# A change to a kernel

A Trainium2 kernel in raw Bass. Each change is traced through the code before it is run; then its result is given, and at the end why.

## The inputs

From the reference program:

~~~python
kernel_name = 'mk_hybrid_d1_jaxref_r8_f8b460'
~~~

The reference program's inputs, by name, type and shape:

~~~text
L0_attn_a_x: float32 [4, 1024, 128]
L0_attn_a_Wqkv: float32 [128, 384]
L0_attn_a_bqkv: float32 [384]
L0_attn_a_Wout: float32 [128, 128]
L0_attn_a_bout: float32 [128]
L0_attn_b_W_qkv: float32 [128, 384]
L0_attn_b_b_qkv: float32 [384]
L0_attn_b_W_out: float32 [128, 128]
L0_attn_b_b_out: float32 [128]
L0_ffn_w_gate: int32 [384, 128]
L0_ffn_w_up: int32 [384, 128]
L0_ffn_w_down: int32 [128, 384]
~~~

## The kernel

This version passes the check below. Parts that the changes do not touch are left out, as marked.

~~~python
# ... lines 1 to 3 stand in the diff
from concourse.alu_op_type import AluOpType as ALU
ACT = mybir.ActivationFunctionType
F32 = mybir.dt.float32
BF16 = mybir.dt.bfloat16
I32 = mybir.dt.int32
AX_X = mybir.AxisListType.X
P = 128
B, S, E, H = 4, 1024, 128, 16
HD = E // H
HIDDEN = 384
FB = HIDDEN // P
EPS = 1e-5
DEQUANT = 1.0 / 127.0
# ... lines 17 to 22 stand in the diff
CHUNKS = B * S // CHUNK
KB = S // P
HG = 4
GROUPS = H // HG
WINDOWS = B * GROUPS
PARTS = 3
PD = PARTS * HD
TERMS = PARTS * PD
SHIFT_ROW = 96
SHIFT_PARTS = 2
VH = HD + 1
VW = KB * HG * VH
VPAD = 32 - VH
BUFS = 3
RING = 3
# ... lines 38 to 44 stand in the diff
        for f in range(2):
            for j in range(KB):
                c0 = max(0, j * P - f * CHUNK) if causal else 0
                if c0 < CHUNK:
# ... lines 49 to 52 left out
        stream = []
        for f in range(2):
            for qb in range(TPC):
                for c in range(HG):
                    width = (TPC * f + qb + 1) * P if causal else S
                    for kh in range(2):
                        w = min(width - kh * CHUNK, CHUNK)
# ... lines 60 to 66 stand in the diff
        total_c, total_s = sum(x[4] for _, x in jobs), sum(slots)
        placed, k, done_c, done_s = [], 0, 0, 0
        for w in slots:
            done_s += w
            slot = []
# ... lines 72 to 79 left out
        for i, (dw, s) in enumerate(self.turn_steps):
            if (dw, s) == (0, self.half_end[0] + 2):
                self.turn_ends[i].append((0, "norm", 0))
            if (dw, s) == (1, 1):
                self.turn_ends[i].append((0, "norm", 1))
# ... lines 85 to 106 stand in the diff
    out_tiles = out.rearrange("b (t p) e -> p (b t) e", p=P)
    KPARTS = 2 * PARTS - 1
    STORES = (PARTS + KPARTS) * SEM_DMA
    LOADS = 3 * PARTS * SEM_DMA
    q_parts = nc.dram_tensor("q_parts", [WINDOWS, HG, PD, S], BF16, kind="Internal").ap()
    k_parts = nc.dram_tensor("k_parts", [WINDOWS, HG, KPARTS * HD, S], BF16, kind="Internal").ap()
    with ExitStack() as ctx:
        def sb(name, shape, dt):
            return ctx.enter_context(nc.sbuf_tensor(name, shape, dt))
        def sem(name):
            return ctx.enter_context(nc.semaphore(name))
        psum = ctx.enter_context(nc.psum_tensor("psum", [P, 8, CHUNK], F32))
# ... lines 119 to 122 left out
        xn = sb("xn", [P, 2, TPC, E], F32)
# ... lines 124 to 131 left out
        qop = sb("qop", [P, BUFS, 2, HG, CHUNK], BF16)
        kop = sb("kop", [P, BUFS, HG, S], BF16)
        probs = sb("probs", [P, PROBS, 2, CHUNK], F32)
# ... lines 135 to 137 left out
        zeros = sb("zeros", [P, HG * TPC], F32)
        shift = sb("shift", [P, 2, SHIFT_PARTS, HG * TPC], BF16)
# ... lines 140 to 147 left out
        wqkv = sb("wqkv", [P, 2, 3, E], F32)
        wout = sb("wout", [P, 2, E], F32)
        bias_row = sb("bias_row", [1, 2, 4, E], F32)
        bqk = sb("bqk", [P, 2, 2], F32)
        bvo = sb("bvo", [P, 2, 2, E], F32)
        early = probs[:].rearrange("p u h q -> p (u h q)")
        wsize = 3 * FB * P
        wint = early[:, 0:wsize].bitcast(I32).rearrange("p (k c d) -> p k c d", k=3, c=FB)
        wflt = early[:, wsize:2 * wsize].rearrange("p (k c d) -> p k c d", k=3, c=FB)
        wqkv_raw = early[:, 2 * wsize:2 * wsize + 6 * E].rearrange("p (l n) -> p l n", l=2)
        bias_raw = early[0:1, 2 * wsize + 6 * E:2 * wsize + 12 * E].rearrange("p (l n) -> p l n", l=2)
        wffn = sb("wffn", [P, 3, FB, P], F32)
        ident = sb("ident", [P, P], F32)
        ident_bf = sb("ident_bf", [P, P], BF16)
# ... lines 162 to 173 stand in the diff
        moment_steps = [sem(f"moment_steps{k}") for k in range(2)]
        var_ready = [sem(f"var_ready{k}") for k in range(2)]
        rstd_ready = [sem(f"rstd_ready{k}") for k in range(2)]
        xn_ready = [sem(f"xn_ready{k}") for k in range(2)]
        xt_psum = [sem(f"xt_psum{k}") for k in range(2)]
        xt_ready = [sem(f"xt_ready{k}") for k in range(2)]
# ... lines 180 to 184 left out
        v_ready = sem("v_ready")
        parts_stored = [sem(f"parts_stored{p}") for p in range(2)]
# ... lines 187 to 196 left out
        scores_ready = sem("scores_ready")
        probs_ready = sem("probs_ready")
        sums_done = sem("sums_done")
# ... lines 200 to 206 left out
        x_mid = sem("x_mid")
# ... lines 208 to 213 left out
        def wait(eng, s, value):
            if isinstance(value, int) and value <= 0:
                return
            eng.wait_ge(s, value)
# ... lines 218 to 222 left out
        def pipeline(eng, body, first=0):
# ... lines 224 to 228 left out
            for n in range(CHUNKS - 2, CHUNKS):
                body(n, n % 2, n)
        def stages(layer, m):
            return m + 2 < CHUNKS, 0 <= m + 1 < CHUNKS, m >= 0, m >= 0 and layer == 0
# ... lines 233 to 261 stand in the diff
                    rows = slice(s * PD, (s + 1) * PD)
                    for f in range(2):
                        src = q_parts[bass.ds(w, 1), :, :, f * CHUNK:(f + 1) * CHUNK]
                        sp.dma_start(qop[rows, buf, f], src.rearrange("o h r t -> r (o h) t")).then_inc(operands_loaded[buf], SEM_DMA)
# ... lines 266 to 286 stand in the diff
                        load_operands(w + 2, (buf + 2) % BUFS)
                    unit = unit_base + plan.units_before
                    for end in ends:
# ... lines 290 to 298 left out
            for c in range(CHUNKS):
                sp.wait_ge(x_new, CHUNKS + c + 1)
                sp.dma_start(out_tiles[:, c * TPC:(c + 1) * TPC, :], x[:, c * TPC:(c + 1) * TPC, :]).then_inc(stored, SEM_DMA)
            sp.wait_ge(stored, CHUNKS * SEM_DMA)
        @block.gpsimd
        def _(pool):
            nc.gpsimd.memset(ident[:], 0.0).then_inc(zeroed, 1)
            nc.gpsimd.memset(mask[:], 0.0).then_inc(zeroed, 1)
            nc.gpsimd.memset(key_mask[:], 0.0).then_inc(zeroed, 1)
            nc.gpsimd.memset(ones[:], 1.0)
            nc.gpsimd.memset(power[:], -0.5)
            nc.gpsimd.memset(zeros[:], 0.0)
            pool.wait_ge(zeroed, 3)
            nc.gpsimd.affine_select(out=ident[:], in_=ident[:], compare_op=ALU.not_equal, fill=1.0, base=0,
                                    pattern=[[-1, P]], channel_multiplier=1).then_inc(zeroed, 1)
            nc.gpsimd.affine_select(out=mask[:, CHUNK - P:], in_=mask[:, CHUNK - P:], compare_op=ALU.is_ge, fill=MASKED, base=0,
                                    pattern=[[-1, P]], channel_multiplier=1)
            nc.gpsimd.affine_select(out=key_mask[:], in_=key_mask[:], compare_op=ALU.is_ge, fill=MASKED, base=0,
                                    pattern=[[1, P]], channel_multiplier=-1)
            pool.wait_ge(zeroed, 4)
            nc.gpsimd.tensor_copy(ident_bf[:], ident[:]).then_inc(consts_ready, 1)
            def inverse_deviation(k, at, count):
                pool.wait_ge(var_ready[k], count)
                nc.gpsimd.tensor_tensor(moments[:, at, 1], moments[:, at, 5], power[:], ALU.pow).then_inc(rstd_ready[k], 1)
            def third_part(g, buf):
# ... lines 324 to 332 stand in the diff
                third_part(n, buf)
            pipeline(pool, first_chunk)
            for layer, plan in enumerate(PLANS):
                pool.wait_ge(v_ready, (layer + 1) * CHUNKS)
                sums_base = layer * WINDOWS * PLANS[0].n
                half_base = layer * 2 * WINDOWS
                def copy_v(w, buf):
                    nc.gpsimd.tensor_copy(vwin[:, buf, :], v[:, bass.ds(w * VW, VW + VPAD)]).then_inc(vwin_ready, 1)
                def split_shift(w, f):
                    half = half_base + 2 * w + f
                    pool.wait_ge(negmax_ready, half + 1)
                    nc.gpsimd.tensor_tensor(shift[:, f, 0, :], negmax[:, f, :], zeros[:], ALU.add).then_inc(shift_begun, 1)
                    pool.wait_ge(shift_begun, half + 1)
# ... lines 346 to 353 stand in the diff
                    if copy:
                        pool.wait_ge(sums_done, sums_base + w * plan.n + 1)
                        copy_v(w + 2, (buf + 2) % BUFS)
# ... lines 357 to 361 left out
                for w in range(WINDOWS - 1 - BUFS, WINDOWS - 1):
                    turn(w, w % BUFS, plan.turn_ends, w + 2 < WINDOWS)
                turn(WINDOWS - 1, (WINDOWS - 1) % BUFS, plan.last_ends, False)
                pool.wait_ge(att_ready, half_base + 2 * WINDOWS + 2)
# ... lines 366 to 391 stand in the diff
                nc.scalar.copy(xt[:, buf, :], psum[:, bank, :]).then_inc(xt_ready[0], 1)
            def take_qk(layer, g, buf, banks):
                for t in range(2):
                    act.wait_ge(qkv_psum, 3 * g + t + 1)
                    if t == 0:
                        wait(act, rem_ready, g - 1)
                        wait(act, parts_stored[buf], (g - buf) * (STORES // 2))
                    src, bias = psum[:, banks + t, :], bqk[:, layer, t:t + 1]
                    nc.scalar.activation(qk[:, buf, t, :], src, ACT.Identity, bias=bias).then_inc(qk_ready, 1)
                    nc.scalar.activation(parts[:, buf, 0, t, :], src, ACT.Identity, bias=bias).then_inc(qk_ready, 1)
# ... lines 402 to 405 left out
                take_qk(0, n, buf, 2 + 3 * buf)
            pipeline(act, first_chunk)
            for layer, plan in enumerate(PLANS):
# ... lines 409 to 426 stand in the diff
                def copy_unit(w, kind, f, unit, static_unit):
                    bank = 2 * (static_unit % 2)
                    act.wait_ge(scores_ready, unit + 1)
                    if kind == "shift":
                        rows = SHIFT_PARTS * HG * TPC
                        nc.scalar.copy(shift_rows[:, f, :], psum[0:rows, bank, 0:P // 2].bitcast(BF16)).then_inc(probs_ready, 1)
                    else:
                        act.wait_ge(att_ready, half_base + 2 * w + f + 1)
                        src = psum[:, bank, :].rearrange("p (t h m) -> p t h m", t=TPC, h=HG)[:, :, :, 0:VH]
# ... lines 436 to 442 stand in the diff
                            copy_sums(w, 1)
                        unit, static_unit = unit + 2, static_unit + 2
                        for jw, kind, f in end:
# ... lines 446 to 458 stand in the diff
                unit += last * plan.units_turn
                unit, _ = turn(last, last_buf, plan.turn_steps[:plan.n - plan.turn], plan.last_ends, unit, unit)
                copy_sums(last, 1)
                copy_unit(last, "norm", 1, unit, unit)
                def silu(g, buf, c):
                    act.wait_ge(gate_up_psum, 2 * FB * g + 2 * c + 1)
                    if c == 0:
                        wait(act, down_psum, g)
                    nc.scalar.activation(hid[:, c, :], psum[:, 2 + 2 * (c % 2), :], ACT.Silu).then_inc(silu_ready, 1)
                def middle(n, buf, m):
# ... lines 469 to 482 left out
                    if out_stage:
                        act.wait_ge(xt_psum[1], g + 3)
                        wait(act, gate_up_psum, 2 * FB * (g + 2))
                        nc.scalar.copy(ffn_xt[:], psum[:, 0, :]).then_inc(xt_ready[1], 1)
                pipeline(act, middle, -2)
# ... lines 488 to 499 stand in the diff
                    col = bass.ds(n * TPC + t, 1)
                    ins = nc.vector.bn_stats(st[:, t, :], x[:, col, :].rearrange("p o e -> p (o e)"))
                ins.then_inc(moment_steps[k], 1)
# ... lines 503 to 514 left out
            def normalise(k, at, n, count, out, before):
                dve.wait_ge(rstd_ready[k], count + 1)
                wait(dve, xt_psum[k], before)
                for t in range(TPC):
                    col = bass.ds(n * TPC + t, 1)
                    ins = nc.vector.tensor_scalar(out[:, t, :], x[:, col, :].rearrange("p o e -> p (o e)"),
                                                  moments[:, at, 0, t:t + 1], moments[:, at, 1, t:t + 1], ALU.subtract, ALU.mult)
                ins.then_inc(xn_ready[k], 1)
# ... lines 523 to 526 left out
            def split_chunk(layer, n, buf, v_bank):
                g = layer * CHUNKS + n
                dve.wait_ge(qk_ready, 4 * (g + 1))
                wait(dve, part3_ready, g - 1)
                nc.vector.tensor_tensor(rem[:, buf], qk[:, buf], parts[:, buf, 0], ALU.subtract).then_inc(rem_ready, 1)
                dve.wait_ge(rem_ready, g + 1)
                wait(dve, parts_stored[buf], (g - buf) * (STORES // 2))
                nc.vector.tensor_copy(parts[:, buf, 1], rem[:, buf]).then_inc(part2_ready, 1)
                dve.wait_ge(qkv_psum, 3 * (g + 1))
                bv = bvo[:, layer, 0, :].rearrange("p (g c d) -> p g c d", g=GROUPS, d=HD)
                vb = v[:, bass.ds((n - buf) * (GROUPS * VW // 2), GROUPS * VW)].rearrange("p (g k c d) -> p g k c d", g=GROUPS, k=KB, d=VH)
                for t in range(TPC):
# ... lines 539 to 561 stand in the diff
                half_base = layer * 2 * WINDOWS
                def run_job(job, index, static_index):
                    f, c, qb, kh, width, diagonal = job
                    slot = static_index % RING
                    src, dst = psum[:, 4 + slot, 0:width], maxima[:, f, c, qb, kh:kh + 1]
                    dve.wait_ge(ring_full, index + 1)
                    if diagonal:
                        dve.sem_inc(begun, 1)
                        nc.vector.tensor_tensor_reduce(out=junk[:, slot, 0:width], in0=src, in1=mask[:, CHUNK - width:], scale=1.0,
                                                       scalar=LOWEST, op0=ALU.add, op1=ALU.max, accum_out=dst).then_inc(ring_free, 1)
                    else:
                        nc.vector.tensor_reduce(dst, src, AX_X, ALU.max).then_inc(ring_free, 1)
# ... lines 574 to 587 left out
                def turn(w, buf, jobs, ends, index, static_index, unit):
# ... lines 589 to 613 left out
                    for f, u in norms:
                        invert_denominators(w, f, u)
                        scales.append(f)
                    for f in scales:
                        scale_sums(w, f)
# ... lines 619 to 625 stand in the diff
                        negate_max(due, index - 1)
                    due = job[0] if plan.ends_half(job) else None
                if due is not None:
# ... lines 629 to 634 left out
                _, unit = turn(last, last % BUFS, plan.last_jobs, plan.last_ends, index, index, last * plan.units_turn + unit)
# ... lines 636 to 638 left out
                def middle(n, buf, m):
# ... lines 640 to 659 left out
                    if out_stage:
                        dve.wait_ge(oproj_psum, g + 3)
                        add_to_x(n + 2, 6, x_mid)
                        dve.wait_ge(x_mid, g + 3)
                        dve.sem_inc(begun, 1)
                        row_moments(1, 2, n + 2, g + 2)
                        normalise(1, 2, n + 2, g + 2, ffn_xn, g + 2)
# ... lines 667 to 692 stand in the diff
                return ins
            def transpose_xn(g, buf, bank):
                pe.wait_ge(xn_ready[0], g + 1)
                transpose_tiles(xn[:, buf], bank).then_inc(xt_psum[0], 1)
            def qkv_products(layer, g, buf, qk_banks, v_bank):
                pe.wait_ge(xt_ready[0], g + 1)
                for t in range(2):
                    mm(psum[:, qk_banks + t, :], wqkv[:, layer, t, :], xt[:, buf, :], start=True, stop=True).then_inc(qkv_psum, 1)
                for t in range(TPC):
                    ins = mm(psum[:, v_bank, t * P:(t + 1) * P], xt[:, buf, t * P:(t + 1) * P], wqkv[:, layer, 2, :],
                             start=True, stop=True)
                ins.then_inc(qkv_psum, 1)
            transpose_xn(0, 0, 0)
            def first_chunk(n, buf, m):
                if m + 1 < CHUNKS:
                    wait(pe, xt_ready[0], n)
                    transpose_xn(n + 1, 1 - buf, 1 - buf)
# ... lines 710 to 717 stand in the diff
                job_base = layer * PLANS[0].jobs_all
                unit_base = layer * PLANS[0].units_all
                sums_base = layer * WINDOWS * PLANS[0].n
                half_base = layer * 2 * WINDOWS
                def run_job(w, buf, job, index, static_index):
                    f, c, qb, kh, width, _ = job
                    slot = 4 + static_index % RING
                    wait(pe, ring_free, index - RING + 1)
                    if (f, c, qb, kh) == (0, 0, 0, 0):
                        earlier = layer * len(range(buf, WINDOWS, BUFS))
                        pe.wait_ge(operands_loaded[buf], (w - buf) * (LOADS // BUFS) + (earlier + 1) * LOADS)
                    mm(psum[:, slot, 0:width], qop[0:SHIFT_ROW, buf, f, c, qb * P:(qb + 1) * P], kop[0:SHIFT_ROW, buf, c, kh * CHUNK:kh * CHUNK + width],
                       start=True, stop=True).then_inc(ring_full, 1)
# ... lines 731 to 744 left out
                def transpose_unit(w, kind, f, unit, static_unit):
                    bank = 2 * (static_unit % 2)
                    half = half_base + 2 * w + f
                    wait(pe, probs_ready, unit - 1)
                    if kind == "shift":
                        pe.wait_ge(shift_ready, half + 1)
                        nc.tensor.transpose(psum[0:SHIFT_PARTS * HG * TPC, bank, 0:P // 2].bitcast(BF16),
                                            shift[:, f].rearrange("p k n -> p (k n)"), ident_bf[:]).then_inc(scores_ready, 1)
                    else:
                        pe.wait_ge(sums_ready, half + 1)
                        transpose_tiles(sums[:, f, :].rearrange("p (t q) -> p t q", t=TPC), bank).then_inc(scores_ready, 1)
                def weighted_sums(w, buf, s, unit):
                    f, j, c0 = plan.steps[s]
                    if s == 0:
                        pe.wait_ge(vwin_ready, layer * WINDOWS + w + 1)
                    if s == plan.half_start[f]:
                        wait(pe, sums_ready, half_base + 2 * w + f)
                    pe.wait_ge(probs_ready, unit + 2)
                    for c in range(HG):
                        slot = (buf * 2 * plan.n + 2 * s + c // 2) % PROBS
                        at = (j * HG + c) * VH
                        ins = mm(psum[32 * c:32 * c + 32, 7, c0:], vwin[:, buf, at:at + 32], probs[:, slot, c % 2, c0:],
                                 start=(j == 0), stop=(s == plan.half_end[f]), tile_position=(0, 32 * c))
                    ins.then_inc(sums_done, 1)
                def turn(w, buf, steps, jobs, ends, index, static_index, unit, static_unit):
                    prev = (0, plan.turn - 1, unit - 2)
                    for (dw, s), slots, end in zip(steps, jobs, ends):
                        for part in range(4):
                            for jw, job in slots[part]:
                                run_job(w + jw, (buf + jw) % BUFS, job, index, static_index)
                                index, static_index = index + 1, static_index + 1
# ... lines 776 to 780 left out
                        unit, static_unit = unit + 2, static_unit + 2
                        for jw, kind, f in end:
                            transpose_unit(w + jw, kind, f, unit, static_unit)
# ... lines 784 to 801 stand in the diff
                last, last_buf = WINDOWS - 1, (WINDOWS - 1) % BUFS
                index, unit = index + last * plan.jobs_turn, unit + last * plan.units_turn
                index, unit, prev = turn(last, last_buf, plan.turn_steps[:plan.n - plan.turn], plan.last_jobs, plan.last_ends,
# ... lines 805 to 808 left out
                pe.wait_ge(probs_ready, unit_base + plan.units_all)
                def middle(n, buf, m):
# ... lines 811 to 824 left out
                    if ffn_stage:
                        gate_up(0)
                        if layer == 0:
                            wait(pe, qk_ready, 4 * (g + CHUNKS))
                        gate_up(1)
                    if out_stage:
                        pe.wait_ge(ot_ready, g + 3)
                        wait(pe, xt_ready[1], g + 2)
                        transpose_tiles(ot, 0).then_inc(ot_psum, 1)
# ... lines 834 to 845 stand in the diff
                        ins.then_inc(oproj_psum, 1)
# ... lines 847 to 855 stand in the diff
                        down(range(TPC // 2))
                    if out_stage:
                        pe.wait_ge(xn_ready[1], g + 3)
                        transpose_tiles(ffn_xn, 0).then_inc(xt_psum[1], 1)
                    if ffn_stage:
                        down(range(TPC // 2, TPC)).then_inc(down_psum, 1)
                pipeline(pe, middle, -2)
                pe.wait_ge(x_new, (layer + 1) * CHUNKS)
# ... lines 864 to 866 left out
def kernel(**inputs):
# ... lines 868 to 872 left out
    for name in _INS:
        a = np.ascontiguousarray(inputs[name])
        arrays[f"in_{name}"] = a
        args.append(nc.dram_tensor(f"in_{name}", a.shape, mybir.dt.from_np(a.dtype), kind="ExternalInput").ap())
# ... lines 877 to 880 left out
~~~

## The check

Each version is built for the chip and then run in the instruction-level simulator with its race detector on. The run must end, and the outputs must be finite and agree with the reference within bounds. A version can fail by a data race, a semaphore race, a deadlock, NaN or inf, wrong values, a read of memory that it has not written, or a refusal by the build. The simulator fills memory that was never written with NaN and refuses most reads of bytes that still belong to an earlier tile.

## Change 1, to the kernel above

~~~diff
--- before.py
+++ after.py
@@ -1,3 +1,4 @@
+import struct
 from contextlib import ExitStack
 import concourse.bass as bass
 from concourse import mybir
@@ -17,6 +18,7 @@
 SCORE_SCALE = float(HD) ** -0.5
 MASKED = -1.0e30
 LOWEST = -3.0e38
+PAIR_OF_ONES = struct.unpack("<f", bytes.fromhex("803f803f"))[0]
 TILES = B * S // P
 CHUNK = 512
 TPC = CHUNK // P
@@ -38,7 +40,7 @@
 PROBS = 6
 SEM_DMA = 16
 class Plan:
-    def __init__(self, causal, turn, cut, idle_steps):
+    def __init__(self, causal, turn, cut, idle_steps, lead):
         self.causal = causal
         self.turn = turn
         self.steps = []
@@ -60,7 +62,6 @@
                         if w > 0:
                             stream.append((f, c, qb, kh, w, causal and kh * CHUNK + w == width))
         cut = len(stream) if cut is None else cut
-        self.before = [(0, x) for x in stream[:cut]]
         jobs = [(0, x) for x in stream[cut:]] + [(1, x) for x in stream[:cut]]
         self.turn_steps = [(0, s) for s in range(turn, n)] + [(1, s) for s in range(turn)]
         slots = [0 if i >= n - idle_steps else CHUNK - self.steps[s][2] for i, (_, s) in enumerate(self.turn_steps) for _ in range(4)]
@@ -85,22 +86,32 @@
             for jw, x in (y for slot in self.turn_jobs[i] for y in slot):
                 if self.ends_half(x):
                     self.turn_ends[i + 1].append((jw, "shift", x[0]))
-        ends = [k for k, (_, x) in enumerate(self.before) if self.ends_half(x)]
-        self.before_shifts = {min(k + 4, len(self.before) - 1): self.before[k][1][0] for k in ends}
+        units = [("exp", s, pair) for s in range(turn) for pair in range(2)]
+        events, due, start = [], {}, None
+        for k, x in enumerate(stream[:cut]):
+            events.append(("job", x))
+            if self.ends_half(x):
+                due[k + 4] = ("shift", x[0])
+                start = k + 4 + lead if x[0] == 0 else start
+            if k in due:
+                events.append(due.pop(k))
+            elif start is not None and k >= start and (k - start) % 3 == 0 and units:
+                events.append(units.pop(0))
+        self.before = events + units + list(due.values())
         own = [i for i, (dw, _) in enumerate(self.turn_steps) if dw == 0]
         self.last_jobs = [[[x for x in slot if x[0] == 0] for slot in self.turn_jobs[i]] for i in own]
         self.last_ends = [[x for x in self.turn_ends[i] if x[0] == 0] for i in own]
-        self.units_before = len(self.before_shifts) + 2 * turn
+        self.units_before = sum(kind != "job" for kind, *_ in self.before)
         self.units_turn = 2 * n + sum(map(len, self.turn_ends))
         self.units_all = (self.units_before + (WINDOWS - 1) * self.units_turn + 2 * len(own)
                           + sum(map(len, self.last_ends)) + 1)
-        self.jobs_before, self.jobs_turn = len(self.before), len(jobs)
+        self.jobs_before, self.jobs_turn = cut, len(jobs)
         self.jobs_all = WINDOWS * len(stream)
         assert self.units_turn % 2 == 0
     def ends_half(self, job):
         f, c, qb, kh, _, _ = job
         return (c, qb, kh) == (HG - 1, TPC - 1, 0 if self.causal and f == 0 else 1)
-PLANS = [Plan(causal=False, turn=3, cut=32 + 22, idle_steps=0), Plan(causal=True, turn=2, cut=None, idle_steps=1)]
+PLANS = [Plan(causal=False, turn=3, cut=32 + 22, idle_steps=0, lead=10), Plan(causal=True, turn=2, cut=None, idle_steps=1, lead=12)]
 def transformer_pair_kernel(nc, x_in, wqkv_a, bqkv_a, wout_a, bout_a, wqkv_b, bqkv_b, wout_b, bout_b,
                             w_gate, w_up, w_down, out):
     x_tiles = x_in.rearrange("b (t p) e -> p (b t) e", p=P)
@@ -162,12 +173,15 @@
         ones = sb("ones", [1, P], F32)
         mask = sb("mask", [P, CHUNK], F32)
         key_mask = sb("key_mask", [P, P], BF16)
-        x_loaded = sem("x_loaded")
-        weights_loaded = sem("weights_loaded")
+        x_loaded = [sem(f"x_loaded{k}") for k in range(3)]
+        qkv_weights_loaded = sem("qkv_weights_loaded")
+        other_weights_loaded = sem("other_weights_loaded")
         zeroed = sem("zeroed")
         consts_ready = sem("consts_ready")
+        v_set = sem("v_set")
         operands_zeroed = sem("operands_zeroed")
         ones_ready = sem("ones_ready")
+        wqkv_ready = sem("wqkv_ready")
         wflt_ready = sem("wflt_ready")
         setup_psum = sem("setup_psum")
         setup_ready = sem("setup_ready")
@@ -233,29 +247,34 @@
         block = ctx.enter_context(nc.Block())
         @block.sync
         def _(sp):
-            for c in range(CHUNKS):
-                sp.dma_start(x[:, c * TPC:(c + 1) * TPC, :], x_tiles[:, c * TPC:(c + 1) * TPC, :]).then_inc(x_loaded, SEM_DMA)
-            for l, (w, b, wo, bo) in enumerate(((wqkv_a, bqkv_a, wout_a, bout_a), (wqkv_b, bqkv_b, wout_b, bout_b))):
-                sp.dma_start(wqkv_raw[:, l, :], w).then_inc(weights_loaded, SEM_DMA)
-                sp.dma_start(wout[:, l, :], wo).then_inc(weights_loaded, SEM_DMA)
-                sp.dma_start(bias_raw[0:1, l, :], b.rearrange("(o n) -> o n", o=1)).then_inc(weights_loaded, SEM_DMA)
-                sp.dma_start(bias_row[0:1, l, 3, :], bo.rearrange("(o n) -> o n", o=1)).then_inc(weights_loaded, SEM_DMA)
+            def load_x(c, loaded):
+                sp.dma_start(x[:, c * TPC:(c + 1) * TPC, :], x_tiles[:, c * TPC:(c + 1) * TPC, :]).then_inc(loaded, SEM_DMA)
+            load_x(0, x_loaded[0])
+            for l, (w, b, bo) in enumerate(((wqkv_a, bqkv_a, bout_a), (wqkv_b, bqkv_b, bout_b))):
+                sp.dma_start(wqkv_raw[:, l, :], w).then_inc(qkv_weights_loaded, SEM_DMA)
+                sp.dma_start(bias_raw[0:1, l, :], b.rearrange("(o n) -> o n", o=1)).then_inc(qkv_weights_loaded, SEM_DMA)
+                sp.dma_start(bias_row[0:1, l, 3, :], bo.rearrange("(o n) -> o n", o=1)).then_inc(qkv_weights_loaded, SEM_DMA)
+            load_x(1, x_loaded[1])
+            for c in range(2, CHUNKS):
+                load_x(c, x_loaded[2])
             for k, w in enumerate((w_gate, w_up)):
-                sp.dma_start(wint[:, k], w.rearrange("(c p) d -> p c d", p=P)).then_inc(weights_loaded, SEM_DMA)
-            sp.dma_start(wint[:, 2], w_down.rearrange("d (c p) -> d c p", p=P)).then_inc(weights_loaded, SEM_DMA)
+                sp.dma_start(wint[:, k], w.rearrange("(c p) d -> p c d", p=P)).then_inc(other_weights_loaded, SEM_DMA)
+            sp.dma_start(wint[:, 2], w_down.rearrange("d (c p) -> d c p", p=P)).then_inc(other_weights_loaded, SEM_DMA)
+            for l, w in enumerate((wout_a, wout_b)):
+                sp.dma_start(wout[:, l, :], w).then_inc(other_weights_loaded, SEM_DMA)
             def store_parts(layer, i, half):
                 n = layer * CHUNKS + i * 2 + half
                 sp.wait_ge(qk_ready, 4 * (n + 1))
                 sp.wait_ge(part2_ready, n + 1)
                 sp.wait_ge(part3_ready, n + 1)
-                cols = slice(half * CHUNK, (half + 1) * CHUNK)
+                cols, sequence = slice(half * CHUNK, (half + 1) * CHUNK), bass.ds(i, 1)
                 q_dst = q_parts.rearrange("(b g) h (i d) t -> b i (g h) d t", g=GROUPS, d=HD)
                 k_dst = k_parts.rearrange("(b g) h (i d) t -> b i (g h) d t", g=GROUPS, d=HD)
                 for k in range(PARTS):
-                    sp.dma_start(q_dst[bass.ds(i, 1), k, :, :, cols].rearrange("o h d t -> (o h) d t"),
+                    sp.dma_start(q_dst[sequence, k, :, :, cols].rearrange("o h d t -> (o h) d t"),
                                  parts[:, half, k, 0, :]).then_inc(parts_stored[half], SEM_DMA)
                 for k in range(KPARTS):
-                    sp.dma_start(k_dst[bass.ds(i, 1), k, :, :, cols].rearrange("o h d t -> (o h) d t"),
+                    sp.dma_start(k_dst[sequence, k, :, :, cols].rearrange("o h d t -> (o h) d t"),
                                  parts[:, half, k % PARTS, 1, :]).then_inc(parts_stored[half], SEM_DMA)
             def load_operands(w, buf):
                 for s in range(PARTS):
@@ -266,21 +285,28 @@
                     src = k_parts[bass.ds(w, 1), :, s * HD:s * HD + PD, :]
                     sp.dma_start(kop[rows, buf], src.rearrange("o h r t -> r (o h) t")).then_inc(operands_loaded[buf], SEM_DMA)
             for layer, plan in enumerate(PLANS):
-                with sp.Fori(0, B) as i:
+                for half in range(2):
+                    store_parts(layer, 0, half)
+                for p in range(2):
+                    sp.wait_ge(parts_stored[p], (layer * B + 1) * STORES)
+                if layer == 0:
+                    sp.wait_ge(ones_ready, 1)
+                load_operands(0, 0)
+                load_operands(1, 1)
+                with sp.Fori(1, B) as i:
                     for half in range(2):
                         store_parts(layer, i, half)
                 for p in range(2):
-                    sp.wait_ge(parts_stored[p], (layer + 1) * CHUNKS // 2 * STORES)
-                unit_base = layer * PLANS[0].units_all
-                if layer == 0:
-                    sp.wait_ge(ones_ready, 3)
+                    sp.wait_ge(parts_stored[p], (layer + 1) * B * STORES)
+                unit = unit_base = layer * PLANS[0].units_all
                 def shift_to_operand(f, buf, unit):
                     sp.wait_ge(probs_ready, unit + 1)
                     sp.dma_start(qop[SHIFT_ROW:SHIFT_ROW + SHIFT_PARTS, buf, f], shift_rows[:, f, :]).then_inc(shift_loaded[f], SEM_DMA)
-                load_operands(0, 0)
-                load_operands(1, 1)
-                for k, f in enumerate(plan.before_shifts.values()):
-                    shift_to_operand(f, 0, unit_base + k)
+                for kind, *what in plan.before:
+                    if kind == "shift":
+                        shift_to_operand(what[0], 0, unit)
+                    if kind != "job":
+                        unit += 1
                 def turn(w, buf, ends, load):
                     if load:
                         sp.wait_ge(sums_done, layer * WINDOWS * PLANS[0].n + w * plan.n + 1)
@@ -324,9 +350,12 @@
                 pool.wait_ge(part2_ready, g + 1)
                 wait(pool, parts_stored[buf], (g - buf) * (STORES // 2))
                 nc.gpsimd.tensor_tensor(parts[:, buf, 2], rem[:, buf], parts[:, buf, 1], ALU.subtract).then_inc(part3_ready, 1)
-            nc.gpsimd.memset(v[:], 1.0).then_inc(operands_zeroed, 1)
             inverse_deviation(0, 0, 1)
+            nc.gpsimd.memset(v[:], 1.0).then_inc(v_set, 1)
             inverse_deviation(0, 1, 2)
+            pool.wait_ge(operands_zeroed, 2)
+            nc.gpsimd.memset(kop[SHIFT_ROW:SHIFT_ROW + SHIFT_PARTS].rearrange("p u h t -> p (u h t)").bitcast(F32),
+                             PAIR_OF_ONES).then_inc(ones_ready, 1)
             def first_chunk(n, buf, m):
                 if m + 2 < CHUNKS:
                     inverse_deviation(0, buf, n + 3)
@@ -346,8 +375,9 @@
                     nc.gpsimd.tensor_tensor(shift[:, f, 1, :], negmax[:, f, :], shift[:, f, 0, :], ALU.subtract).then_inc(shift_ready, 1)
                 copy_v(0, 0)
                 copy_v(1, 1)
-                for f in plan.before_shifts.values():
-                    split_shift(0, f)
+                for kind, *what in plan.before:
+                    if kind == "shift":
+                        split_shift(0, what[0])
                 pool.wait_ge(xn_ready[0], (layer + 1) * CHUNKS)
                 nc.gpsimd.tensor_tensor(x[:], x[:], bvo[:, layer, 1:2, :].broadcast_to([P, TILES, E]), ALU.add).then_inc(x_biased, 1)
                 def turn(w, buf, ends, copy):
@@ -366,26 +396,27 @@
                 def middle(n, buf, m):
                     out_stage, _, _, qkv_stage = stages(layer, m)
                     g = layer * CHUNKS + n
-                    if qkv_stage:
-                        inverse_deviation(0, buf, g + CHUNKS + 1)
                     if out_stage:
                         wait(pool, ot_psum, g + 2)
                         windows_of = bass.ds((n + 2 - buf) * (GROUPS // 2), GROUPS) if not isinstance(n, int) else \
                             slice((n + 2) // 2 * GROUPS, ((n + 2) // 2 + 1) * GROUPS)
                         src = att[:, windows_of, TPC * buf:TPC * (buf + 1), :].rearrange("p g t e -> p t g e")
                         nc.gpsimd.tensor_copy(ot[:].rearrange("p t (g e) -> p t g e", g=GROUPS), src).then_inc(ot_ready, 1)
+                    if qkv_stage:
+                        inverse_deviation(0, buf, g + CHUNKS + 1)
+                    if out_stage:
                         inverse_deviation(1, 2, g + 3)
                     if qkv_stage:
                         third_part(g + CHUNKS, buf)
                 pipeline(pool, middle, -2)
         @block.scalar
         def _(act):
+            act.wait_ge(zeroed, 1)
+            for tile in (qop[64:P].rearrange("p u f h t -> p (u f h t)"), kop[64:P].rearrange("p u h t -> p (u h t)")):
+                nc.scalar.copy(tile.bitcast(F32), zeros[64:P, 0:1].broadcast_to([P - 64, BUFS * HG * S // 2])).then_inc(operands_zeroed, 1)
             act.wait_ge(setup_psum, 1)
-            nc.scalar.copy(bqk[:].rearrange("p l t -> p (l t)"), psum[:, 0, 0:4])
-            nc.scalar.copy(bvo[:].rearrange("p l t e -> p (l t e)"), psum[:, 1, :]).then_inc(setup_ready, 1)
-            for k in range(3):
-                act.wait_ge(setup_psum, 2 + k)
-                nc.scalar.copy(wffn[:, k].rearrange("p c d -> p (c d)"), psum[:, 2 + k, 0:HIDDEN]).then_inc(setup_ready, 1)
+            nc.scalar.copy(bqk[:].rearrange("p l t -> p (l t)"), psum[:, 6, 0:4])
+            nc.scalar.copy(bvo[:].rearrange("p l t e -> p (l t e)"), psum[:, 7, :]).then_inc(setup_ready, 1)
             def copy_xt(g, buf, bank):
                 act.wait_ge(xt_psum[0], g + 1)
                 wait(act, qkv_psum, 3 * (g - 1))
@@ -409,18 +440,17 @@
                 unit_base = layer * PLANS[0].units_all
                 sums_base = layer * WINDOWS * PLANS[0].n
                 half_base = layer * 2 * WINDOWS
-                def exp_units(w, wmod, s, unit, static_unit):
+                def exp_unit(w, wmod, s, pair, unit, static_unit):
                     f, j, c0 = plan.steps[s]
-                    for pair in range(2):
-                        bank = 2 * ((static_unit + pair) % 2)
-                        slot = (wmod * 2 * plan.n + 2 * s + pair) % PROBS
-                        act.wait_ge(scores_ready, unit + pair + 1)
-                        if pair == 0:
-                            before = w * plan.n + s + 1 - PROBS // 2
-                            if not (isinstance(before, int) and before <= 0):
-                                act.wait_ge(sums_done, sums_base + before)
-                        nc.scalar.activation(probs[:, slot, :, c0:], psum[:, bank:bank + 2, c0:], ACT.Exp,
-                                             scale=SCORE_SCALE).then_inc(probs_ready, 1)
+                    bank = 2 * (static_unit % 2)
+                    slot = (wmod * 2 * plan.n + 2 * s + pair) % PROBS
+                    act.wait_ge(scores_ready, unit + 1)
+                    if pair == 0:
+                        before = w * plan.n + s + 1 - PROBS // 2
+                        if not (isinstance(before, int) and before <= 0):
+                            act.wait_ge(sums_done, sums_base + before)
+                    nc.scalar.activation(probs[:, slot, :, c0:], psum[:, bank:bank + 2, c0:], ACT.Exp,
+                                         scale=SCORE_SCALE).then_inc(probs_ready, 1)
                 def copy_sums(w, f):
                     act.wait_ge(sums_done, sums_base + w * plan.n + plan.half_end[f] + 1)
                     nc.scalar.copy(sums[:, f, :], psum[:, 7, :]).then_inc(sums_ready, 1)
@@ -436,7 +466,8 @@
                         nc.scalar.copy(att_raw[:, f], src).then_inc(probs_ready, 1)
                 def turn(w, buf, steps, ends, unit, static_unit):
                     for (dw, s), end in zip(steps, ends):
-                        exp_units(w + dw, (buf + dw) % BUFS, s, unit, static_unit)
+                        for pair in range(2):
+                            exp_unit(w + dw, (buf + dw) % BUFS, s, pair, unit + pair, static_unit + pair)
                         if s == plan.half_start[1]:
                             copy_sums(w + dw, 0)
                         if dw == 1 and s == 0:
@@ -446,13 +477,18 @@
                             copy_unit(w + jw, kind, f, unit, static_unit)
                             unit, static_unit = unit + 1, static_unit + 1
                     return unit, static_unit
+                if layer == 0:
+                    for k in range(3):
+                        act.wait_ge(setup_psum, 2 + k)
+                        nc.scalar.copy(wffn[:, k].rearrange("p c d -> p (c d)"), psum[:, k, 0:HIDDEN]).then_inc(setup_ready, 1)
                 unit = unit_base
-                for f in plan.before_shifts.values():
-                    copy_unit(0, "shift", f, unit, unit)
-                    unit += 1
-                for s in range(plan.turn):
-                    exp_units(0, 0, s, unit, unit)
-                    unit += 2
+                for kind, *what in plan.before:
+                    if kind == "shift":
+                        copy_unit(0, "shift", what[0], unit, unit)
+                    elif kind == "exp":
+                        exp_unit(0, 0, what[0], what[1], unit, unit)
+                    if kind != "job":
+                        unit += 1
                 windows(act, lambda w, buf: turn(w, buf, plan.turn_steps, plan.turn_ends, w * plan.units_turn + unit,
                                                  buf * plan.units_turn + unit), WINDOWS - 1)
                 last, last_buf = WINDOWS - 1, (WINDOWS - 1) % BUFS
@@ -488,12 +524,6 @@
         @block.vector
         def _(dve):
             dve.sem_inc(att_ready, 2)
-            dve.wait_ge(weights_loaded, 11 * SEM_DMA)
-            for l in range(2):
-                for dst, src in ((wqkv[:, l], wqkv_raw[:, l]), (bias_row[0:1, l, 0:3], bias_raw[:, l])):
-                    nc.vector.tensor_copy(dst.rearrange("p t (h d) -> p t h d", d=HD),
-                                          src.rearrange("p (h t d) -> p t h d", t=3, d=HD))
-            nc.vector.tensor_scalar(wflt, wint, DEQUANT, None, ALU.mult).then_inc(wflt_ready, 1)
             def row_moments(k, at, n, count):
                 st, mo = stats[:, at], moments[:, at]
                 for t in range(TPC):
@@ -539,23 +569,31 @@
                     src = psum[:, v_bank, t * P:(t + 1) * P].rearrange("p (g c d) -> p g c d", g=GROUPS, d=HD)
                     ins = nc.vector.tensor_tensor(vb[:, :, TPC * buf + t, :, 0:HD], src, bv, ALU.add)
                 ins.then_inc(v_ready, 1)
-            dve.wait_ge(x_loaded, CHUNKS * SEM_DMA)
-            for n in range(2):
-                row_moments(0, n, n, n)
-                normalise(0, n, n, n, xn[:, n], 0)
-            dve.wait_ge(setup_ready, 4)
-            dve.wait_ge(operands_zeroed, 1)
+            def order_columns(l):
+                for dst, src in ((wqkv[:, l], wqkv_raw[:, l]), (bias_row[0:1, l, 0:3], bias_raw[:, l])):
+                    ins = nc.vector.tensor_copy(dst.rearrange("p t (h d) -> p t h d", d=HD),
+                                                src.rearrange("p (h t d) -> p t h d", t=3, d=HD))
+                ins.then_inc(wqkv_ready, 1)
+            dve.wait_ge(x_loaded[0], SEM_DMA)
+            row_moments(0, 0, 0, 0)
+            dve.wait_ge(qkv_weights_loaded, 6 * SEM_DMA)
+            order_columns(0)
+            normalise(0, 0, 0, 0, xn[:, 0], 0)
+            order_columns(1)
+            dve.wait_ge(x_loaded[1], SEM_DMA)
+            row_moments(0, 1, 1, 1)
+            normalise(0, 1, 1, 1, xn[:, 1], 0)
+            dve.wait_ge(x_loaded[2], (CHUNKS - 2) * SEM_DMA)
+            dve.wait_ge(setup_ready, 1)
+            dve.wait_ge(v_set, 1)
             def first_chunk(n, buf, m):
                 if m + 2 < CHUNKS:
                     row_moments(0, buf, n + 2, n + 2)
+                    normalise(0, buf, n + 2, n + 2, xn[:, buf], n + 1)
                 split_chunk(0, n, buf, 4 + 3 * buf)
-                if m + 2 < CHUNKS:
-                    normalise(0, buf, n + 2, n + 2, xn[:, buf], n + 1)
             pipeline(dve, first_chunk)
-            nc.vector.memset(qop[64:P], 0.0).then_inc(ones_ready, 1)
-            nc.vector.memset(kop[64:P], 0.0).then_inc(ones_ready, 1)
-            dve.wait_ge(ones_ready, 2)
-            nc.vector.memset(kop[SHIFT_ROW:SHIFT_ROW + SHIFT_PARTS], 1.0).then_inc(ones_ready, 1)
+            dve.wait_ge(other_weights_loaded, 5 * SEM_DMA)
+            nc.vector.tensor_scalar(wflt, wint, DEQUANT, None, ALU.mult).then_inc(wflt_ready, 1)
             for layer, plan in enumerate(PLANS):
                 job_base = layer * PLANS[0].jobs_all
                 unit_base = layer * PLANS[0].units_all
@@ -619,7 +657,9 @@
                     return index, unit
                 index = job_base
                 due = None
-                for dw, job in plan.before:
+                for kind, job, *_ in plan.before:
+                    if kind != "job":
+                        continue
                     run_job(job, index, index)
                     index += 1
                     if due is not None:
@@ -667,26 +707,20 @@
                     if qkv_stage:
                         if m == 0:
                             dve.wait_ge(vwin_ready, WINDOWS)
-                        split_chunk(1, n, buf, 6)
+                        split_chunk(1, n, buf, 1)
                 pipeline(dve, middle, -2)
         @block.tensor
         def _(pe):
             mm = nc.tensor.matmul
-            pe.wait_ge(weights_loaded, 11 * SEM_DMA)
-            pe.wait_ge(wflt_ready, 1)
             pe.wait_ge(consts_ready, 1)
+            pe.wait_ge(wqkv_ready, 2)
             for l in range(2):
                 for t in range(2):
-                    mm(psum[:, 0, 2 * l + t:2 * l + t + 1], bias_row[0:1, l, t, :], ones[0:1, 0:1], start=True, stop=True)
+                    mm(psum[:, 6, 2 * l + t:2 * l + t + 1], bias_row[0:1, l, t, :], ones[0:1, 0:1], start=True, stop=True)
             for l in range(2):
-                mm(psum[:, 1, 2 * l * E:2 * l * E + E], ones[0:1, :], bias_row[0:1, l, 2, :], start=True, stop=True)
-                ins = mm(psum[:, 1, 2 * l * E + E:2 * l * E + 2 * E], ones[0:1, :], bias_row[0:1, l, 3, :], start=True, stop=True)
+                mm(psum[:, 7, 2 * l * E:2 * l * E + E], ones[0:1, :], bias_row[0:1, l, 2, :], start=True, stop=True)
+                ins = mm(psum[:, 7, 2 * l * E + E:2 * l * E + 2 * E], ones[0:1, :], bias_row[0:1, l, 3, :], start=True, stop=True)
             ins.then_inc(setup_psum, 1)
-            for k in range(3):
-                for c in range(FB):
-                    ins = nc.tensor.transpose(psum[:, 2 + k, c * P:(c + 1) * P], wflt[:, k, c, :], ident[:])
-                ins.then_inc(setup_psum, 1)
-            pe.wait_ge(setup_ready, 4)
             def transpose_tiles(src, bank):
                 for t in range(TPC):
                     ins = nc.tensor.transpose(psum[:, bank, t * P:(t + 1) * P], src[:, t, :], ident[:])
@@ -710,8 +744,12 @@
                 wait(pe, qk_ready, 4 * (n - 1))
                 wait(pe, v_ready, n - 1)
                 qkv_products(0, n, buf, 2 + 3 * buf, 4 + 3 * buf)
+            pe.wait_ge(setup_ready, 1)
             pipeline(pe, first_chunk)
-            pe.wait_ge(ones_ready, 3)
+            def transpose_weights(k):
+                for c in range(FB):
+                    ins = nc.tensor.transpose(psum[:, k, c * P:(c + 1) * P], wflt[:, k, c, :], ident[:])
+                ins.then_inc(setup_psum, 1)
             for layer, plan in enumerate(PLANS):
                 pe.wait_ge(qk_ready, 4 * (layer + 1) * CHUNKS)
                 pe.wait_ge(v_ready, (layer + 1) * CHUNKS)
@@ -784,18 +822,24 @@
                             unit, static_unit = unit + 1, static_unit + 1
                     return index, unit, prev
                 index, unit = job_base, unit_base
-                for k, (dw, job) in enumerate(plan.before):
-                    run_job(0, 0, job, index, index)
-                    index += 1
-                    if k in plan.before_shifts:
-                        transpose_unit(0, "shift", plan.before_shifts[k], unit, unit)
-                        unit += 1
-                for s in range(plan.turn):
-                    scores(0, 0, s, 0, unit, unit)
-                    scores(0, 0, s, 1, unit + 1, unit + 1)
-                    if s:
-                        weighted_sums(0, 0, s - 1, unit - 2)
-                    unit += 2
+                for kind, *what in plan.before:
+                    if kind == "job":
+                        run_job(0, 0, what[0], index, index)
+                        index += 1
+                        if layer == 0 and index in (4, 8, 12):
+                            pe.wait_ge(wflt_ready, 1)
+                            transpose_weights(index // 4 - 1)
+                        continue
+                    if layer == 0 and unit == 0:
+                        pe.wait_ge(setup_ready, 4)
+                    if kind == "shift":
+                        transpose_unit(0, "shift", what[0], unit, unit)
+                    else:
+                        s, pair = what
+                        scores(0, 0, s, pair, unit, unit)
+                        if s and pair:
+                            weighted_sums(0, 0, s - 1, unit - 3)
+                    unit += 1
                 windows(pe, lambda w, buf: turn(w, buf, plan.turn_steps, plan.turn_jobs, plan.turn_ends,
                                                 w * plan.jobs_turn + index, buf * plan.jobs_turn + index,
                                                 w * plan.units_turn + unit, buf * plan.units_turn + unit), WINDOWS - 1)
@@ -834,12 +878,10 @@
                     if ffn_stage:
                         gate_up(2)
                     if qkv_stage:
-                        wait(pe, xt_ready[0], g + CHUNKS)
+                        wait(pe, v_ready, g + CHUNKS)
                         transpose_xn(g + CHUNKS, buf, 1)
                     if out_stage:
                         pe.wait_ge(ot_t_ready, g + 3)
-                        if layer == 0:
-                            wait(pe, v_ready, g + CHUNKS)
                         wait(pe, x_mid, g + 2)
                         for t in range(TPC):
                             ins = mm(psum[:, 6, t * P:(t + 1) * P], ot_t[:, t * P:(t + 1) * P], wout[:, layer, :], start=True, stop=True)
@@ -847,9 +889,7 @@
                     if qkv_stage:
                         if ffn_stage:
                             pe.wait_ge(hid_ready, FB * (g + 1) + 2)
-                        if out_stage:
-                            pe.wait_ge(x_mid, g + 3)
-                        qkv_products(1, g + CHUNKS, buf, 4, 6)
+                        qkv_products(1, g + CHUNKS, buf, 4, 1)
                     if ffn_stage:
                         pe.wait_ge(hid_ready, FB * (g + 2))
                         wait(pe, x_new, g + 1)
~~~

### Trace

1. Hunks in order.
- Constants, Plan: `PAIR_OF_ONES`; `before` becomes a list of job, shift and exp events, with `lead`.
- Semaphores: `x_loaded[3]`, `qkv_weights_loaded`, `other_weights_loaded`, `v_set`, `wqkv_ready`.
- SP: load order; sequence 0 stored, then windows 0 and 1 loaded, before the loop over 1..3.
- Pool: `v` memset moved; `kop[96:98]` set to ones after `operands_zeroed` 2; order in `middle`.
- ACT: zeroes `qop[64:P]` and `kop[64:P]` from `zeros` after `zeroed` 1; setup copies read banks 6 and 7; wffn copies read banks 0..2, later; `exp_unit` handles one pair.
- DVE: column ordering, `x_loaded` waits, dequant after the first chunks, operand memsets removed; v bank 6 becomes 1.
- PE: setup banks 6 and 7, weight transposes after jobs 4, 8, 12, event loop, waits in `middle`.

2. Plan, layer 0. The stream has 2·4·4·2 = 64 jobs, cut 54. The half f=0 ends at k=31, so its shift is due at k=35, and exps may start at 45, then 48 and 51. Three exps fall inside; turn=3 gives six units, and three follow. f=1 does not end before 54. Units before = 7.
Layer 1: f=0 has widths 128..512 with only kh=0, so 16 jobs; f=1 has 32; all 48 are before. f=0 ends at k=15, shift due at 19, exps from 31 at 31, 34, 37, 40. The f=1 end at 47 puts its shift in `due`, appended last. Units: 4 exps and 2 shifts, total 6. SP, Pool, ACT and PE walk the same list.

3. `weighted_sums(0, 0, s - 1, unit - 3)` waits for `probs_ready` of `unit - 1`. With exps contiguous, (s-1,0) is unit-3 and (s-1,1) is unit-2, so both are covered and both were issued earlier. The f=1 shift in layer 1 comes last, after the exps. In `turn`, `prev` uses unit-2 there, giving a wait for `unit`, which covers every earlier unit and asks only for issued ones. No deadlock here.

4. SP, early loads. `parts_stored[p]` is awaited at (layer·4+1)·128: one sequence per half, STORES = (3+5)·16 = 128. Only sequence 0's stores are outstanding then, so the full count means they landed. Windows 0..3 belong to sequence 0, so windows 0 and 1 read finished bytes. In layer 1, loads into buffers 0 and 1 come after `qk_ready` of layer 1, which PE produces only in `middle`, after layer 0's attention. Ordered.

5. Input semaphores. `x_loaded[0]` and `[1]` carry one DMA each, and `[2]` carries six, awaited at 6·16. The qkv group has 2·3 = 6 DMAs, awaited at 6·16; the other has 3+2 = 5, awaited at 5·16. All are full counts. PE reads `wqkv` after `wqkv_ready` 2.

6. PSUM. Setup uses banks 6 and 7; first chunks use 2..4 and 5..7, and `pe.wait_ge(setup_ready, 1)` precedes them. The weight transposes use banks 0..2 while jobs use 4..6. PE has waited for all `qk_ready` and `v_ready` of layer 0, so the xt and qk readers are done. Unit 0 uses bank 0 after `setup_ready` 4, i.e. after the three ACT copies. The exps overwrite `wflt` in `probs` only after that as well. Closed.

7. `kop` ones. Pool waits `operands_zeroed` 2 and then writes rows 96..97; SP waits `ones_ready` 1, which implies both ACT copies. Shapes: qop holds 3·2·4·512 = 12288 bf16 = 6144 fp32 per partition; kop holds 3·4·1024 = 12288 bf16, the same. `BUFS * HG * S // 2` = 6144. The bytes 80 3f 80 3f are two bf16 ones. Sizes and values fit.

8. The source of the ACT copies. ACT begins with `act.wait_ge(zeroed, 1)` and reads `zeros[64:P, 0:1].broadcast_to(...)`. Who wrote `zeros`, and does `zeroed` 1 cover it? Pool's order is: `memset(ident[:], 0.0).then_inc(zeroed, 1)`, `mask` with +1, `key_mask` with +1, then `ones`, `power`, and last `nc.gpsimd.memset(zeros[:], 0.0)` with no increment. So `zeroed` reaches 1 when the ident memset ends, with five memsets still to go, `zeros` last. Even value 3 would come from `key_mask`, ahead of `zeros`.

9. Is there another order? ACT's first instruction is that wait, and nothing before it waits on Pool. The left-out ranges near the block begin after semaphore creation; the printed ACT section and the printed Pool memsets are contiguous with the changed lines. Before the change the printed reader of `zeros` was Pool's own `split_shift`, so no cross-engine increment existed. The new cross-engine read has none. The engines have separate instruction streams and order only through semaphores, as the Trainium skill's architecture page states.

10. Timing. After ident, Pool must still run the 512-wide mask memset and three others before `zeros`. ACT can start as soon as the first finishes, so it most likely reads `zeros` unwritten, i.e. NaN. Unless that read is refused first, rows 64..127 of qop and kop would then take NaN. The operand loads cover rows 0..71 (3·24) and the shift rows 96..97, so rows 72..95, which the matmuls over 0..95 read, would keep it and spoil the scores. The same missing order is thus a race in all schedules and a NaN or a read of unwritten memory in the likely one.

11. Remaining places. `v_set` is awaited before `split_chunk` writes `v`. In `middle`, v moves to bank 1: `qkv_products` waits `xt_ready[0]`, so ACT has read bank 1, and `transpose_xn` waits `v_ready`, g+CHUNKS, so DVE has drained the previous v. Bank 6's former sharing with the output projection disappears, which accounts for the removed `x_mid` wait.

12. Weighing. One fault is found: ACT's read of `zeros` and Pool's memset of `zeros` have no order between them. It is met in the first instructions. The race detector should name the pair; a NaN or never-written report is the alternative form of the same fault. The forecast is a data race.

Verdict before the run: it fails with a data race (chance of passing: 4 in 100).

### Result

The version failed with a data race.

~~~text
RaceCondition: Single-core race (core 0)
WRITE(zeros) without proper synchronization with prior op READ(zeros) which is Activation instruction #2, but this WRITE is only synchronized with Activation instructions through #0.
Prior Instruction I-1248 : ACT TensorCopy out=[dt.float32@kop_set+393216:[[6144, 64], [1, 6144]]] in=[dt.float32@zeros_set+1024:[[16, 64], [0, 6144]]]  update:S[operands_zeroed]++1
Current Instruction I-760 :  PL Memset out=[dt.float32@zeros_set:[[16, 128], [1, 16]]] mode=Const constant=0 
~~~

## Trying a fix

Steps 8 to 10 found this fault. I-760 is Pool's memset of `zeros`; prior I-1248, Activation #2, is the `kop` copy reading it from partition 64 (16 · 64 = 1024). The repair puts that memset first with its own increment and raises Pool's two waits.

~~~diff
--- before.py
+++ after.py
@@ -329,4 +329,5 @@
         @block.gpsimd
         def _(pool):
+            nc.gpsimd.memset(zeros[:], 0.0).then_inc(zeroed, 1)
             nc.gpsimd.memset(ident[:], 0.0).then_inc(zeroed, 1)
             nc.gpsimd.memset(mask[:], 0.0).then_inc(zeroed, 1)
@@ -334,6 +335,5 @@
             nc.gpsimd.memset(ones[:], 1.0)
             nc.gpsimd.memset(power[:], -0.5)
-            nc.gpsimd.memset(zeros[:], 0.0)
-            pool.wait_ge(zeroed, 3)
+            pool.wait_ge(zeroed, 4)
             nc.gpsimd.affine_select(out=ident[:], in_=ident[:], compare_op=ALU.not_equal, fill=1.0, base=0,
                                     pattern=[[-1, P]], channel_multiplier=1).then_inc(zeroed, 1)
@@ -342,5 +342,5 @@
             nc.gpsimd.affine_select(out=key_mask[:], in_=key_mask[:], compare_op=ALU.is_ge, fill=MASKED, base=0,
                                     pattern=[[1, P]], channel_multiplier=-1)
-            pool.wait_ge(zeroed, 4)
+            pool.wait_ge(zeroed, 5)
             nc.gpsimd.tensor_copy(ident_bf[:], ident[:]).then_inc(consts_ready, 1)
             def inverse_deviation(k, at, count):
~~~

ACT's wait for `zeroed` 1 now counts the increment of the `zeros` memset, so both copies read finished zeros. Pool's count grows by one: four memsets, then the `ident` select as the fifth, matching waits 4 and 5. Later increments follow the counted one in Pool's order. The main risk is a second fault in the rearranged startup or `middle` that this early stop hid; the printed orders there appear closed. Chance of passing: 78 in 100.

The patched version failed with a data race.

~~~text
RaceCondition: Serialization hazard (Pool instruction with Q7 core 6 writing SBUF partitions 96-111 then Pool instruction with Q7 core 0 writing SBUF partitions 96-111): the earlier instruction is Pool instruction #18 and engine Pool is only synchronized with Pool instructions through #16 when the current instruction issues; two Q7 cores both reading, or both writing, the same 16 SBUF partitions at the same time can corrupt data and hang the Pool engine (seen on trn2 hardware). Make the Pool engine wait for the earlier instruction's completion before it issues the current one.
Earlier instruction:
I-777 :  PL TensorTensor wait:S[var_ready0]>=2 out=[dt.float32@moments_set+28:[[72, 128], [1, 4]]] in=[dt.float32@moments_set+44:[[72, 128], [1, 4]], dt.float32@power_set:[[4, 128], [1, 4]]] op=AluOpType.pow  update:S[rstd_ready0]++1
Current instruction:
[cut]
~~~

### A second try, on top of the first

The race on `zeros` no longer shows; another fault that it hid does. The cut message names I-777, Pool #18, with Pool synchronized only through #16. I-777 is `inverse_deviation(0, 1, 2)`, whose Q7 core 6 writes partitions 96-111. The instruction after it is change 1's memset of `kop[SHIFT_ROW:SHIFT_ROW + SHIFT_PARTS]`: it starts at partition 96, so core 0 serves it. The wait for `operands_zeroed` orders only ACT's copies. Pool must wait for I-777's own increment, `rstd_ready[0]` at 2. The same slip stands behind the memset: the first `inverse_deviation` of `first_chunk` runs over 128 partitions, its core 6 again on 96-111. A wait for `ones_ready` 1 closes that side. The other printed Pool operands start at partition 0.

~~~diff
--- before.py
+++ after.py
@@ -355,6 +355,8 @@
             inverse_deviation(0, 1, 2)
             pool.wait_ge(operands_zeroed, 2)
+            pool.wait_ge(rstd_ready[0], 2)
             nc.gpsimd.memset(kop[SHIFT_ROW:SHIFT_ROW + SHIFT_PARTS].rearrange("p u h t -> p (u h t)").bitcast(F32),
                              PAIR_OF_ONES).then_inc(ones_ready, 1)
+            pool.wait_ge(ones_ready, 1)
             def first_chunk(n, buf, m):
                 if m + 2 < CHUNKS:
~~~

Only Pool's two `inverse_deviation(0, ...)` calls have raised `rstd_ready[0]` by then, so 2 means the second has completed; the memset alone raises `ones_ready`, so 1 means it has completed. Both counted increments are already issued when Pool waits, so neither wait adds a deadlock. Full-partition neighbours are now separated on both sides. What remains is a later fault, in the event loop or `middle`, that neither run reached. Chance of passing: 80 in 100.

The patched version passed the check.

The second run confirms that both named races are gone; the patched version was not run on a chip. The patch cures both. The first forecast's "the printed orders there appear closed" is false: Pool's `kop` memset had no order against its neighbour. The wait for `ones_ready` follows from the code, but no run tested it alone. Pool gives up the overlap around that memset. Moving the ones write to another engine would also do.

## Why change 1 failed

The first rule is that a semaphore value proves only the writes that are complete when it is reached. Before the change, the printed reader of `zeros` was Pool's own `split_shift`, on the same queue and behind `v_ready` and `negmax_ready`.

The second rule is that Pool's program order does not order its Q7 cores against each other, as the Trainium skill's GPSIMD page states. The cores are counted from the operand's start partition, so neighbouring Pool instructions with different starts can put two cores on the same 16 partitions. Where both cores read, or both write, these partitions, the later one must then wait for the earlier one's completion. The memset of ones in `kop` that this one replaces ran on DVE, where no Q7 cores take part.

A chip could be harmed too. The Trainium skill's architecture page has the engines running in parallel, ordered only by semaphores. ACT could copy old SBUF bytes into operand rows, and rows 72..95, which no load fills and the matmuls read, could spoil the maxima. The chip outcome is not run.

The trace in hindsight. The forecast was right, and step 8 decided it by asking which memset brings `zeroed` to 1. Its counts hold.

Step 4 is false in "`qk_ready` of layer 1, which PE produces": ACT increments it in `take_qk`, and PE produces `qkv_psum`. The ordering drawn from it still stands.

The result settles step 10's doubt about timing, since the read was recorded before the write. The NaN it predicted was not reported. Step 11 rests partly on left-out ACT and DVE lines of `middle`.

Step 12's "One fault is found" left a second fault in the change. Step 7 checked the `kop` memset's sizes, values and order after ACT, but not its order against the Pool instructions on either side. The first try's run showed the fault on the earlier side, and the patched version passed.

To carry over. When a change gives an existing constant tile a reader on another engine, find which instruction brings the awaited semaphore to the awaited value. Confirm that the tile's own write is that instruction or is proved complete by it. When a change gives Pool a compute instruction whose operands start at another partition than those of the Pool instructions before or after it, compare the Q7 cores that serve each 16 partitions.
